# A change to a kernel

A Trainium2 kernel in raw Bass. Each change is traced through the code before it is run; then its result is given, and at the end why.

## The inputs

From the reference program:

~~~python
kernel_name = 'mk_recurrent_d1_jaxref_r8_9edaf7'
_drawn_inputs = setup_inputs
def setup_inputs(seed: int=0):
    np.random.seed(seed)
    _w = jnp.asarray
    def _L0_attn_setup():
        import jax, jax.numpy as jnp
        import numpy as np
        import math
        B, S, D = (1, 256, 512)
        H, KV, HD = (32, 8, 128)
        GROUPS = H // KV
        SYS_LEN, IMG_LEN = (35, 72)
        ENH, SUP = (1.5, 0.5)
        ROPE_BASE = 10000.0
        def _rope_cos_sin(seq_len, dtype):
            inv_freq = 1.0 / ROPE_BASE ** (jnp.arange(0, HD, 2, dtype=jnp.float32) / HD)
            pos = jnp.arange(seq_len, dtype=jnp.float32)
            freqs = pos[:, None] * inv_freq[None, :]
            emb = jnp.concatenate([freqs, freqs], axis=-1)
            return (jnp.cos(emb).astype(dtype), jnp.sin(emb).astype(dtype))
        def _rotate_half(x):
            x1, x2 = (x[..., :HD // 2], x[..., HD // 2:])
            return jnp.concatenate([-x2, x1], axis=-1)
        key = jax.random.key(seed)
        ks = jax.random.split(key, 5)
        scale = 0.02
        return {'hidden_states': jax.random.normal(ks[0], (B, S, D), dtype=jnp.float32), 'wq': jax.random.normal(ks[1], (H * HD, D), dtype=jnp.float32) * scale, 'wk': jax.random.normal(ks[2], (KV * HD, D), dtype=jnp.float32) * scale, 'wv': jax.random.normal(ks[3], (KV * HD, D), dtype=jnp.float32) * scale, 'wo': jax.random.normal(ks[4], (D, H * HD), dtype=jnp.float32) * scale}
    _L0_attn_in = _L0_attn_setup()
    def _L0_ffn_setup():
        import jax, jax.numpy as jnp
        import numpy as np
        LORA_SCALE = 16.0 / jnp.sqrt(16.0)
        TOP_K = 2
        key = jax.random.key(seed)
        k1, k2, k3, k4 = jax.random.split(key, 4)
        B_, S, D, O, E, R = (4, 256, 512, 512, 4, 16)
        x = jax.random.normal(k1, (B_, S, D), dtype=jnp.float32)
        router_w = jax.random.normal(k2, (E, D), dtype=jnp.float32) * 0.02
        A = jax.random.normal(k3, (E, R, D), dtype=jnp.float32) * 0.02
        B = jax.random.normal(k4, (O,), dtype=jnp.float32)
        B = jax.random.normal(k4, (E, O, R), dtype=jnp.float32) * 0.02
        return {'x': x, 'router_w': router_w, 'A': A, 'B': B}
    _L0_ffn_in = _L0_ffn_setup()
    _d = {'L0_attn_hidden_states': _L0_attn_in['hidden_states'], 'L0_attn_wq': _L0_attn_in['wq'], 'L0_attn_wk': _L0_attn_in['wk'], 'L0_attn_wv': _L0_attn_in['wv'], 'L0_attn_wo': _L0_attn_in['wo'], 'L0_ffn_router_w': _L0_ffn_in['router_w'], 'L0_ffn_A': _L0_ffn_in['A'], 'L0_ffn_B': _L0_ffn_in['B']}
    _x0 = _d['L0_attn_hidden_states']
    _d['L0_attn_hidden_states'] = jax.random.normal(jax.random.fold_in(jax.random.key(seed), 1), (8, 256, 512), dtype=_x0.dtype)
    del _x0
    return _d
def setup_inputs(seed=0):
    import zlib
    import numpy as np
    out = dict(_drawn_inputs(seed))
    spreads = {}
    factors = {'L0_attn_wq': 8.0,
     'L0_attn_wk': 8.0,
     'L0_attn_wv': 8.0,
     'L0_attn_wo': 8.0,
     'L0_ffn_router_w': 8.0,
     'L0_ffn_A': 8.0,
     'L0_ffn_B': 8.0}
    for name, (base, spread) in spreads.items():
        noise = np.random.default_rng([zlib.crc32(name.encode()), seed]).standard_normal(out[name].shape)
        drawn = base * np.exp(spread * noise) if base else spread * noise
        out[name] = jnp.asarray(drawn.astype(out[name].dtype))
    for name, factor in factors.items():
        out[name] = (out[name] * factor).astype(out[name].dtype)
    return out
~~~

## The kernel

This version passes the check below. Parts that the changes do not touch are left out, as marked.

~~~python
from contextlib import ExitStack
import numpy as np
import concourse.bass as bass
from concourse import mybir
F32 = mybir.dt.float32
F32R = mybir.dt.float32r
ALU = mybir.AluOpType
ACT = mybir.ActivationFunctionType
AX = mybir.AxisListType
P = 128
BATCHES, SEQ, DM = 8, 256, 512
HEADS, KV_HEADS, HD = 32, 8, 128
GROUP = HEADS // KV_HEADS
EXPERTS, RANK = 4, 16
LORA_SCALE = 16.0 / 16.0 ** 0.5
SYS_LEN, IMG_LEN, ENHANCE, SUPPRESS = 35, 72, 1.5, 0.5
ROPE_BASE = 10000.0
EPS = 1e-5
TOKENS = BATCHES * SEQ
TILES = TOKENS // P
BLOCK = 2 * SEQ
BLOCKS = TOKENS // BLOCK
BLOCK_TILES = BLOCK // P
UNITS = KV_HEADS * BLOCKS
ITEMS = 4 * UNITS
DC = DM // P
ROWS = P + SEQ
MASKED = 3.0e38
WK, WQ, WV, WO = 0, 1, 5, 6
CHUNKS = 10
AR = EXPERTS * RANK + EXPERTS
T_COSQ, T_SINQ, T_COSK, T_SINK, T_MASK, T_RATIO, T_IDENT = 0, 256, 512, 768, 1024, 1280, 1408
T_COLS = 1536
K, H0, H1, H2, H3 = range(5)
KINDS = ["k", "h0", "h1", "h2", "h3"]
BUF = {K: 0, H0: 1, H1: 0, H2: 1, H3: 1}
V, VT0, VT1 = 5, 6, 7
def build(nc, x, w_seq, a_r, b_t, tables, out):
    g_dram = nc.dram_tensor("gate_scratch", (TILES, P, DM), F32).ap()
# ... lines 40 to 42 left out
    with ctx:
        def sb(name, shape, dt=F32, scope=ctx):
            return scope.enter_context(nc.sbuf_tensor(name, shape, dt))
        def pb(name, shape):
            return ctx.enter_context(nc.psum_tensor(name, shape, F32))
        def sem(name):
            return ctx.enter_context(nc.semaphore(name))
# ... lines 50 to 55 left out
        AR_END = TILES * DM - ffn_bytes // 4 + DC * AR
# ... lines 57 to 67 left out
        bT = sb("bT", [EXPERTS * RANK, DM], F32, ffn_scope)
        gm_T = sb("gm_T", [EXPERTS * RANK, BLOCK], F32, ffn_scope)
        silu = sb("silu", [P, 2, DM], F32, ffn_scope)
        ffn_scope.close()
        y_sum = sb("y_sum", [P, TILES, DM])
        w_hi = sb("w_hi", [P, CHUNKS, 512], F32R)
        w_lo = sb("w_lo", [P, CHUNKS, 512], F32R)
# ... lines 75 to 91 left out
        stats = sb("stats", [P, BLOCK_TILES, 6])
        meanvar = sb("meanvar", [P, TILES, 2])
        rstd = sb("rstd", [P, TILES])
        minus_half = sb("minus_half", [P, TILES])
        attn_hi = sb("attn_hi", [P, GROUP, BLOCK], F32R)
        attn_lo = sb("attn_lo", [P, GROUP, BLOCK], F32R)
# ... lines 98 to 106 left out
        landing = [raw[:, 0, :], raw[:, 1, :], v_T[:, :], probs[:, :, :].rearrange("p h k -> p (h k)")[:, 0:512]]
        first_banks = [t_ps[:, 0, :], t_ps[:, 1, :], pv_ps[:, :], o_ps[:, :]]
        tables_in = sem("tables_in")
        x_in = [sem(f"x_in{b}") for b in range(BLOCKS)]
        x0_in = [sem(f"x0_in{t}") for t in range(BLOCK_TILES)]
        ar_in = sem("ar_in")
        bT_in = sem("bT_in")
        stat_done = sem("stat_done")
        aggr_done = sem("aggr_done")
# ... lines 116 to 118 left out
        norm_done = sem("norm_done")
        xpose_done = sem("xpose_done")
        xhi_done = sem("xhi_done")
        xlo_done = sem("xlo_done")
# ... lines 123 to 158 left out
        pT_ready = sem("pT_ready")
        pv_done = sem("pv_done")
        attnhi_done = sem("attnhi_done")
        attn_ready = sem("attn_ready")
        o_done = sem("o_done")
        y_added = sem("y_added")
        y_cleared = sem("y_cleared")
        xg_in = sem("xg_in")
        y_gated = sem("y_gated")
        y_final = sem("y_final")
        out_done = sem("out_done")
        X_FIRST = 2 * BLOCK_TILES
        steps = [("x", t) for t in range(X_FIRST, TILES)]
        for b in range(BLOCKS):
            steps += [("ar", b), ("mt", b)]
        steps += [("route", 0), ("route", 1)]
        for b in range(BLOCKS):
            steps += [("gt", b)] + [("d", BLOCK_TILES * b + t) for t in range(BLOCK_TILES)]
        places = [(0, 0, 3)] + [(0, j, p) for j in (1, 2) for p in (0, 1, 3)]
        places += [(0, 3, 0), (0, 3, 1), (0, 3, 3)]
        places += [(1, 0, 0), (1, 0, 1), (1, 0, 3), (1, 1, 0), (1, 1, 3), (1, 2, 1), (1, 2, 3), (1, 3, 2), (1, 3, 3)]
        for u in range(2, BLOCKS):
            places += [(u, j, p) for j in range(4) for p in ((0, 1, 3), (0, 3), (1, 3), (0, 1, 3))[j]]
        side_plan, through_ps = {}, 0
        for place, (what, i) in zip(places, steps):
            side_plan[place] = (what, i, through_ps)
            through_ps += what != "route"
        assert len(places) >= len(steps)
        SIDE_X = TILES - X_FIRST
        def side_uses(u, j, p):
            return sum(1 for at, (what, _, _) in side_plan.items() if at < (u, j, p) and what != "route")
        def wait_side(eng, uses):
            if uses > SIDE_X:
                eng.wait_ge(side_out, uses - SIDE_X)
            elif uses:
                eng.wait_ge(xlo_done, X_FIRST + uses)
        silu_at = {i: before + 1 - SIDE_X for what, i, before in side_plan.values() if what == "d"}
        def side_at(u, j, p):
            return side_plan.get((u, j, p)) if isinstance(u, int) else None
        block = ctx.enter_context(nc.Block())
        FINAL = UNITS - BLOCKS
        LAST = UNITS - 1
        def slots(eng, u):
            return {c: (4 * u + c if isinstance(u, int) else eng.snap(4 * u + c)) for c in range(-4, 6)}
        def units(eng, u):
            return [u + c if isinstance(u, int) or c == 0 else eng.snap(u + c) for c in range(3)]
        def is_unit(u, n):
            return isinstance(u, int) and u == n
        def value(eng, v):
            return v if isinstance(v, int) else eng.snap(v)
        @block.sync
        def _(sp):
            for t in range(BLOCK_TILES):
                sp.dma_start(x_sb[:, t, :], x_t[t, :, :]).then_inc(x0_in[t], 16)
            for c in range(len(landing)):
                sp.dma_start(landing[c], w_seq[c, :, :]).then_inc(raw_in[c % 2], 16)
            for b in range(1, BLOCKS):
                sp.dma_start(x_sb[:, BLOCK_TILES * b:BLOCK_TILES * (b + 1), :],
                             x_t[BLOCK_TILES * b:BLOCK_TILES * (b + 1), :, :].rearrange("t p d -> p t d"))\
                  .then_inc(x_in[b], 16)
            for c in range(len(landing), WO + 2):
                before = c - len(landing) if c < WO else c - 2
                sp.wait_ge(w_ready[before], 1)
                sp.dma_start(raw[:, c % 2, :], w_seq[c, :, :]).then_inc(raw_in[c % 2], 16)
            sp.wait_ge(xpose_done, -(-AR_END // DM))
            sp.dma_start(ar_raw[:, :, :], a_r).then_inc(ar_in, 16)
            sp.wait_ge(xpose_done, TILES)
            sp.dma_start(bT[:, :], b_t).then_inc(bT_in, 16)
            def load_chunk(g, c):
                before = (c - 2) % CHUNKS
                sp.wait_ge(w_ready[before], value(sp, g + 1 if c >= 2 else g))
                sp.dma_start(raw[:, c % 2, :], w_seq[value(sp, g * CHUNKS + c), :, :]).then_inc(raw_in[c % 2], 16)
            with sp.Fori(0, KV_HEADS - 1) as g:
                for c in range(WO + 2, CHUNKS):
                    load_chunk(g, c)
                g_next = sp.snap(g + 1)
                for c in range(WO + 2):
                    load_chunk(g_next, c)
            for c in range(WO + 2, CHUNKS):
                load_chunk(KV_HEADS - 1, c)
            for r in range(2):
                sp.wait_ge(gate_out[r], 16 * TILES // 2)
            for c in range(CHUNKS - 2, CHUNKS):
                sp.wait_ge(w_ready[c], KV_HEADS)
            with sp.Fori(0, TILES) as t:
                sp.dma_start(raw[:, 0, :], x_t[t, :, :]).then_inc(xg_in, 16)
                sp.dma_start(raw[:, 1, :], g_dram[t, :, :]).then_inc(xg_in, 16)
                sp.wait_ge(y_final, value(sp, t + 1))
                sp.dma_start(out_t[t, :, :], y_sum[:, t, :]).then_inc(out_done, 16)
            sp.wait_ge(out_done, 16 * TILES)
        @block.gpsimd
        def _(pool):
            nc.gpsimd.memset(minus_half[:, :], -0.5).then_inc(half_done, 1)
            nc.gpsimd.memset(zero[:, :], 0.0).then_inc(zero_done, 1)
            pool.wait_ge(half_done, 1)
            pool.wait_ge(zero_done, 1)
            def inverse_std(b):
                s = slice(BLOCK_TILES * b, BLOCK_TILES * (b + 1))
                pool.wait_ge(vareps_done, b + 1)
                nc.gpsimd.tensor_tensor(rstd[:, s], meanvar[:, s, 1], minus_half[:, s], ALU.pow).then_inc(rstd_done, 1)
            def split(g, c):
                r = c % 2
                pool.wait_ge(raw_in[r], value(pool, 16 * (CHUNKS // 2 * g + c // 2 + 1)))
                nc.gpsimd.tensor_tensor(w_hi[:, c, :], raw[:, r, :], zero[:, 0:1].to_broadcast([P, 512]),
                                        ALU.add).then_inc(whi_done, 1)
                pool.wait_ge(whi_done, value(pool, CHUNKS * g + c + 1))
                nc.gpsimd.tensor_tensor(w_lo[:, c, :], raw[:, r, :], w_hi[:, c, :].bitcast(F32),
                                        ALU.subtract).then_inc(w_ready[c], 1)
            def sin_product(kind, count):
                s = T_SINK if kind == K else T_SINQ
                v = rot[:, BUF[kind], :].rearrange("p (b t) -> p b t", b=2)
                pool.wait_ge(rot_done[kind], count)
                nc.gpsimd.tensor_tensor(v, v, tab[:, s:s + SEQ].unsqueeze(1).to_broadcast([P, 2, SEQ]),
                                        ALU.mult).then_inc(sin_done[kind], 1)
            def first_low(c):
                src = landing[c] if c < len(landing) else raw[:, c % 2, :]
                pool.wait_ge(whi_done, c + 1)
                nc.gpsimd.tensor_tensor(w_lo[:, c, :], src, w_hi[:, c, :].bitcast(F32), ALU.subtract)\
                    .then_inc(w_ready[c], 1)
            inverse_std(0)
            for c in range(WQ + 2):
                first_low(c)
            inverse_std(1)
            first_low(WQ + 2)
            pool.wait_ge(tables_in, 16)
            sin_product(K, 1)
            sin_product(H0, 1)
            first_low(WQ + 3)
            sin_product(H1, 1)
            first_low(WV)
            sin_product(H2, 1)
            inverse_std(2)
            inverse_std(3)
            def group(g, g_next):
                u0 = value(pool, 4 * g)
                for i in range(BLOCKS):
                    last = g_next is None and i == BLOCKS - 1
                    own = value(pool, u0 + i + 1)
                    ahead = None if last else value(pool, u0 + i + 2)
                    for j in range(4):
                        if j == 0:
                            sin_product(H3, own)
                        if i == 0 and j == 2:
                            pool.wait_ge(proj_done[VT1], own)
                            split(g, WO)
                            split(g, WO + 1)
                        if j > 0 and not last:
                            sin_product((K, H0)[j - 1] if j < 3 else H1, ahead)
                        if i == 0 and j == 2:
                            split(g, WO + 2)
                            split(g, WO + 3)
                        if j == 3 and not last:
                            sin_product(H2, ahead)
                        if g_next is None:
                            continue
                        used = value(pool, 4 * g + 4) if (i, j) in ((2, 2), (2, 3), (3, 0), (3, 1), (3, 2)) else None
                        if (i, j) == (2, 2):
                            pool.wait_ge(proj_done[K], used)
                            split(g_next, WK)
                        elif (i, j) in ((2, 3), (3, 0), (3, 1)):
                            h = {(2, 3): 0, (3, 0): 1, (3, 1): 2}[i, j]
                            pool.wait_ge(proj_done[H0 + h], used)
                            split(g_next, WQ + h)
                        elif (i, j) == (3, 2):
                            pool.wait_ge(proj_done[H3], used)
                            split(g_next, WQ + 3)
                            pool.wait_ge(proj_done[V], used)
                            split(g_next, WV)
            with pool.Fori(0, KV_HEADS - 1) as g:
                group(g, pool.snap(g + 1))
            group(KV_HEADS - 1, None)
        def three_pass(dst, w, x0):
            for c in range(DC):
                for n, (a, x) in enumerate(((0, xT_hi), (0, xT_lo), (1, xT_hi))):
                    mm = nc.tensor.matmul(dst, w(a, c), x[:, c, bass.ds(x0, BLOCK)], start=(c == 0 and n == 0),
                                          stop=(c == DC - 1 and n == 2))
            return mm
        def turn_x(t, bank):
            nc.tensor.wait_ge(norm_done, t + 1)
            for c in range(DC):
                mm = nc.tensor.transpose(bank[:, c * P:(c + 1) * P], x_sb[:, t, c * P:(c + 1) * P], ident)
            return mm.then_inc(xpose_done, 1)
        def pe_side(u, j, p):
            side = side_at(u, j, p)
            if side is None:
                return
            pe = nc.tensor
# ... lines 346 to 353 left out
            if what == "x":
                pe.wait_ge(norm_done, i + 1)
                for c in range(DC):
                    mm = nc.tensor.transpose(o_ps[:, c * P:(c + 1) * P], x_sb[:, i, c * P:(c + 1) * P], ident)
                mm.then_inc(xpose_done, 1)
            elif what == "ar":
                if i == 0:
                    pe.wait_ge(ar_done, 1)
                    pe.wait_ge(xlo_done, TILES)
                three_pass(o_ps[0:AR, :], lambda w, c: (ar_hi, ar_lo)[w][:, c, :], BLOCK * i).then_inc(side_ps, 1)
            elif what == "mt":
# ... lines 365 to 368 left out
            elif what == "gt":
                if i == 0:
                    pe.wait_ge(gm_done, 1)
                    pe.wait_ge(bT_in, 16)
                for t in range(BLOCK_TILES):
                    mm = nc.tensor.transpose(o_ps[0:EXPERTS * RANK, t * P:(t + 1) * P],
                                             mid[:, t0 + t, 0:EXPERTS * RANK], ident)
                mm.then_inc(side_ps, 1)
            else:
                t = i % BLOCK_TILES
                nc.tensor.matmul(o_ps[:, :], gm_T[:, t * P:(t + 1) * P], bT[:, :], start=True, stop=True)\
                    .then_inc(side_ps, 1)
        def project(kind, bank, chunk, x0, weights):
            nc.tensor.wait_ge(w_ready[chunk], weights)
            three_pass(bank[:, :], lambda w, c: (w_hi, w_lo)[w][:, chunk, c * P:(c + 1) * P], x0)\
                .then_inc(proj_done[kind], 1)
        def scores(b, hp):
            k0, k1 = slice(SEQ * b, SEQ * b + P), slice(SEQ * b, SEQ * b + SEQ)
            for h in range(2):
                head = 2 * hp + h
                nc.tensor.matmul(s_ps[:, h, 0:2 * P].rearrange("p (s k) -> p s k", s=2), q_hi[:, head, k0],
                                 k_parts[:, :, k0], start=True, stop=False)
                nc.tensor.matmul(s_ps[:, h, 0:P], q_lo[:, head, k0], k_hi[:, k0], start=False, stop=True)
                late = slice(SEQ * b + P, SEQ * b + SEQ)
                for n, (a, k) in enumerate(((q_hi, k_hi), (q_hi, k_lo), (q_lo, k_hi))):
                    mm = nc.tensor.matmul(s_ps[:, h, 2 * P:], a[:, head, late], k[:, k1], start=(n == 0), stop=(n == 2))
            mm.then_inc(scores_done, 1)
# ... lines 396 to 408 left out
        def output_tile(at, j, first_tile=False):
            pe = nc.tensor
            b, t = ((j - 3) % 4) // 2, ((j - 3) % 4) % 2
            pe.wait_ge(attn_ready, at(-1 if t == 0 else -2))
            if not first_tile:
                pe.wait_ge(y_added, at(-3))
            rows = slice(SEQ * b + P * t, SEQ * b + P * (t + 1))
            for h in range(GROUP):
                for i, (a, w) in enumerate(((attn_hi, w_hi), (attn_hi, w_lo), (attn_lo, w_hi))):
                    mm = nc.tensor.matmul(o_ps[:, :], a[:, h, rows], w[:, WO + h, :], start=(h == 0 and i == 0),
                                          stop=(h == GROUP - 1 and i == 2))
            mm.then_inc(o_done, 1)
        def pe_unit(u):
            pe = nc.tensor
            first, last = is_unit(u, 0), is_unit(u, LAST)
            c0, c1, c2 = units(pe, u)
            n4 = slots(pe, u)
            x_own = value(pe, (u % BLOCKS) * BLOCK)
            x_next = value(pe, ((u + 1) % BLOCKS) * BLOCK)
            w_own = value(pe, u // BLOCKS + 1)
            w_next = value(pe, (u + 1) // BLOCKS + 1)
            for j in range(4):
                n = n4[j]
                def tile_out():
                    if first and j < 3:
                        return
                    if j == 3:
                        for h in range(GROUP):
                            pe.wait_ge(w_ready[WO + h], w_own)
                    if isinstance(u, int) and u < BLOCKS:
                        wait_side(pe, side_uses(u, j, 2 if j != 2 else 0))
                    output_tile(lambda c: n4[j + c], j, first_tile=first)
                if j == 2:
                    tile_out()
                pe_side(u, j, 0)
                if j == 0:
                    pe.wait_ge(cos_done[H2], c1)
                    pe.wait_ge(cos_done[H1], c1)
                    project(H3, bank_a, WQ + 3, x_own, w_own)
                    pe_side(u, j, 1)
                    project(V, bank_b, WV, x_own, w_own)
                elif j in (1, 2):
# ... lines 451 to 459 left out
                    if not last:
                        if j == 1:
                            if isinstance(u, int) and u < BLOCKS - 1:
                                pe.wait_ge(xlo_done, BLOCK_TILES * (u + 2))
                            project(K, bank_b, WK, x_next, w_next)
                        else:
                            pe.wait_ge(cos_done[K], c2)
                            project(H0, bank_b, WQ, x_next, w_next)
                    pe_side(u, j, 1)
                elif not last:
                    pe.wait_ge(v_ready[1], c1)
                    project(H1, bank_a, WQ + 1, x_next, w_next)
                    pe_side(u, j, 1)
                    pe.wait_ge(cos_done[H0], c2)
                    project(H2, bank_b, WQ + 2, x_next, w_next)
                if j != 2:
                    tile_out()
                if not (first and j == 0):
                    prob_value(lambda c: n4[j + c], j, v_count=c1 if j > 0 else c0, first_items=first and j == 1)
                pe_side(u, j, 2)
                pe.wait_ge(probs_ready, n4[j + 1])
                if not (first and j == 0):
                    pe.wait_ge(pT_ready, n)
                for h in range(2):
# ... lines 484 to 499 left out
        def _(pe):
            pe.wait_ge(tables_in, 16)
            for t in range(BLOCK_TILES):
                turn_x(t, first_banks[t])
            pe.wait_ge(xlo_done, BLOCK_TILES)
            project(K, bank_b, WK, 0, 1)
            project(H0, bank_a, WQ, 0, 1)
            pe.wait_ge(cos_done[K], 1)
            project(H1, bank_b, WQ + 1, 0, 1)
            pe.wait_ge(cos_done[H0], 1)
            project(H2, bank_a, WQ + 2, 0, 1)
            for t in range(BLOCK_TILES, 2 * BLOCK_TILES):
                turn_x(t, first_banks[t % BLOCK_TILES])
            for kind in (K, H0, H1):
                pe.wait_ge(q_ready[kind], 1)
            scores(0, 0)
            for u in range(BLOCKS):
                pe_unit(u)
            with pe.Fori(BLOCKS, LAST) as u:
                pe_unit(u)
            pe_unit(LAST)
            n = 4 * UNITS
            for m in range(n, n + 3):
                output_tile(lambda c: m + c, m % 4)
                if m == n:
                    prob_value(lambda c: m + c, 0, v_count=UNITS)
        def x_high(t, bank):
            nc.scalar.wait_ge(xpose_done, t + 1)
            nc.scalar.activation(xT_hi[:, :, t * P:(t + 1) * P], bank.rearrange("p (c t) -> p c t", c=DC),
                                 ACT.Copy).then_inc(xhi_done, 1)
        def store_silu(t):
            nc.scalar.wait_ge(side_out, silu_at[t])
            nc.scalar.dma_start(g_dram[t, :, :], silu[:, t % 2, :]).then_inc(gate_out[t % 2], 16)
        def act_side(u, j, p):
            side = side_at(u, j, p)
            if side is None:
                return
            act = nc.scalar
            what, i, before = side
            if what == "x":
                x_high(i, o_ps[:, :])
            elif what == "ar":
                act.wait_ge(side_ps, before + 1 - SIDE_X)
                nc.scalar.activation(mid_T[:, :], o_ps[0:AR, :], ACT.Copy).then_inc(side_out, 1)
            elif what == "route" and i == 1:
                act.wait_ge(gate_shift, 1)
                nc.scalar.activation(gate[:, :, :], gate[:, :, :], ACT.Exp).then_inc(gate_exp, 1)
            elif what == "gt":
                act.wait_ge(side_ps, before + 1 - SIDE_X)
                nc.scalar.activation(gm_T[:, :], o_ps[0:EXPERTS * RANK, :], ACT.Copy).then_inc(side_out, 1)
            elif what == "d":
                if i >= 1:
                    store_silu(i - 1)
                act.wait_ge(side_ps, before + 1 - SIDE_X)
                if i >= 2:
                    act.wait_ge(gate_out[i % 2], 16 * (i // 2))
                nc.scalar.activation(silu[:, i % 2, :], o_ps[:, :], ACT.Tanh).then_inc(tanh_done, 1)
        def swap_halves(kind, bank, count, before, before_count):
            act = nc.scalar
            act.wait_ge(proj_done[kind], count)
            if before is not None:
                act.wait_ge(sum_done[before], before_count)
            r = rot[:, BUF[kind], :]
            half = HD // 2
            nc.scalar.activation(r[0:half, :], bank[half:HD, :], ACT.Copy)
            nc.scalar.activation(r[half:HD, :], bank[0:half, :], ACT.Copy).then_inc(rot_done[kind], 1)
        def q_high(kind, count, used):
            act = nc.scalar
            act.wait_ge(sum_done[kind], count)
            if used is not None:
                act.wait_ge(scores_done, used)
            nc.scalar.activation(q_hi[:, kind - H0, :], cosx[:, BUF[kind], :], ACT.Copy).then_inc(qhi_done[kind], 1)
        def k_high(b, count, used):
            act = nc.scalar
            act.wait_ge(sum_done[K], count)
            if used is not None:
                act.wait_ge(scores_done, used)
            s = slice(SEQ * b, SEQ * (b + 1))
            nc.scalar.activation(k_hi[:, s], k_full[:, s], ACT.Copy).then_inc((qhi_done[K], khi1_done)[b], 1)
        def v_high(b, count, used):
            act = nc.scalar
            act.wait_ge(proj_done[VT0 + b], count)
            if used is not None:
                act.wait_ge(pv_done, used)
            nc.scalar.activation(v_hi[:, 2 * b:2 * b + 2, :], bank_a[:, 0:SEQ].rearrange("p (k d) -> p k d", k=2),
                                 ACT.Copy).then_inc(vhi_done[b], 1)
        def attn_high(n, j, old=None):
            act = nc.scalar
            i = (j - 1) % 4
            act.wait_ge(pv_done, n)
            if old is not None:
                act.wait_ge(o_done, old)
            nc.scalar.activation(attn_hi[:, 2 * (i % 2):2 * (i % 2) + 2, SEQ * (i // 2):SEQ * (i // 2 + 1)],
                                 pv_ps[:, :].rearrange("p (h q) -> p h q", h=2), ACT.Copy).then_inc(attnhi_done, 1)
        def act_unit(u):
            act = nc.scalar
            first, last = is_unit(u, 0), is_unit(u, LAST)
            c0, c1, c2 = units(act, u)
            n4 = slots(act, u)
            for j in range(4):
                n = n4[j]
                act.wait_ge(scores_done, n4[j + 1])
                if first and j == 0:
                    act.wait_ge(w_ready[WQ + 2], 1)
                else:
                    act.wait_ge(pT_ps, n)
                nc.scalar.activation(probs[:, :, 0:P], s_ps[:, :, P:2 * P], ACT.Copy).then_inc(hilo_done, 1)
                act_side(u, j, 0)
                if j == 0:
                    q_high(H2, c1, None if first else n4[0])
                    swap_halves(H3, bank_a, c1, H2, c1)
                    act_side(u, j, 1)
                elif j == 1:
                    v_high(0, c1, None if first else n4[-2])
                elif j == 2 and not last:
                    k_high(0, c2, n4[2])
# ... lines 616 to 628 left out
                if j == 0:
                    act.wait_ge(proj_done[V], c1)
                    if not first:
                        act.wait_ge(proj_done[VT1], c0)
                    nc.scalar.activation(v_T[:, :], bank_b[:, :], ACT.Copy).then_inc(vT_done, 1)
                    q_high(H3, c1, None if first else n4[0])
                elif j == 1 and not last:
                    swap_halves(K, bank_b, c2, H1, c1)
                    act_side(u, j, 1)
                elif j == 2:
                    v_high(1, c1, None if first else n4[0])
                    if not last:
                        swap_halves(H0, bank_b, c2, H3, c1)
                        act_side(u, j, 1)
                elif j == 3 and not last:
                    swap_halves(H2, bank_b, c2, H0, c2)
                    q_high(H1, c2, n4[3])
                if not (first and j == 0):
                    attn_high(n, j, None if first else n4[(-3, -2, -2, 0)[j]])
                act_side(u, j, 2)
                act.wait_ge(pT_ps, n4[j + 1])
                if not (first and j == 0):
                    act.wait_ge(pv_done, n)
                nc.scalar.activation(pT_hi[:, :, :], t_ps[:, :, 0:ROWS], ACT.Copy).then_inc(pThi_done, 1)
                act_side(u, j, 3)
                if isinstance(u, int) and (u, j) == (BLOCKS - 1, 3):
                    store_silu(TILES - 1)
        @block.scalar
        def _(act):
            nc.scalar.dma_start(tab[:, :], tables).then_inc(tables_in, 16)
            def first_high(c):
                src = landing[c] if c < len(landing) else raw[:, c % 2, :]
                nc.scalar.activation(w_hi[:, c, :], src, ACT.Copy).then_inc(whi_done, 1)
            for i in range(2):
                act.wait_ge(raw_in[i], 32)
            for c in range(WQ + 2):
                first_high(c)
            for t in range(BLOCK_TILES):
                x_high(t, first_banks[t])
            first_high(WQ + 2)
            swap_halves(K, bank_b, 1, None, None)
            act.wait_ge(raw_in[0], 48)
            first_high(WQ + 3)
            swap_halves(H0, bank_a, 1, None, None)
            k_high(0, 1, None)
            act.wait_ge(raw_in[1], 48)
            first_high(WV)
            q_high(H0, 1, None)
            swap_halves(H1, bank_b, 1, K, 1)
            q_high(H1, 1, None)
            swap_halves(H2, bank_a, 1, H0, 1)
            for t in range(BLOCK_TILES, 2 * BLOCK_TILES):
                x_high(t, first_banks[t % BLOCK_TILES])
            k_high(1, 1, None)
            for u in range(BLOCKS):
                act_unit(u)
            with act.Fori(BLOCKS, LAST) as u:
                act_unit(u)
            act_unit(LAST)
            attn_high(4 * UNITS, 0)
        def statistics(b):
            dve = nc.vector
            if b:
                dve.wait_ge(x_in[b], 16)
            s = slice(BLOCK_TILES * b, BLOCK_TILES * (b + 1))
            for i in range(BLOCK_TILES):
                if b == 0:
                    dve.wait_ge(x0_in[i], 16)
                ins = nc.vector.bn_stats(stats[:, i, :], x_sb[:, BLOCK_TILES * b + i, :])
            ins.then_inc(stat_done, 1)
            dve.wait_ge(stat_done, b + 1)
            for i in range(BLOCK_TILES):
                ins = nc.vector.bn_aggr(meanvar[:, BLOCK_TILES * b + i, :], stats[:, i, :])
            ins.then_inc(aggr_done, 1)
            dve.wait_ge(aggr_done, b + 1)
            nc.vector.tensor_scalar(meanvar[:, s, 1], meanvar[:, s, 1], EPS, None, ALU.add).then_inc(vareps_done, 1)
        def normalise(b):
            nc.vector.wait_ge(rstd_done, b + 1)
            for t in range(BLOCK_TILES * b, BLOCK_TILES * (b + 1)):
                nc.vector.tensor_scalar(x_sb[:, t, :], x_sb[:, t, :], meanvar[:, t, 0:1], rstd[:, t:t + 1],
                                        ALU.subtract, ALU.mult).then_inc(norm_done, 1)
        def x_low(t, bank):
            s = slice(t * P, (t + 1) * P)
            nc.vector.wait_ge(xhi_done, t + 1)
            return nc.vector.tensor_tensor(xT_lo[:, :, s], bank.rearrange("p (c t) -> p c t", c=DC),
                                           xT_hi[:, :, s].bitcast(F32), ALU.subtract).then_inc(xlo_done, 1)
        def split_ar():
            dve = nc.vector
            dve.wait_ge(ar_in, 16)
            nc.vector.tensor_copy(ar_hi[:, :, :], ar_raw[:, :, :]).then_inc(arhi_done, 1)
            dve.wait_ge(arhi_done, 1)
            nc.vector.tensor_tensor(ar_lo[:, :, :], ar_raw[:, :, :], ar_hi[:, :, :].bitcast(F32), ALU.subtract)\
                .then_inc(ar_done, 1)
        def dve_side(u, j, p):
            side = side_at(u, j, p)
            if side is None:
                return
            dve = nc.vector
            what, i, before = side
            if what == "x":
                x_low(i, o_ps[:, :])
            elif what == "mt":
                dve.wait_ge(side_ps, before + 1 - SIDE_X)
                nc.vector.tensor_copy(mid[:, BLOCK_TILES * i:BLOCK_TILES * (i + 1), :],
                                      o_ps[:, 0:BLOCK_TILES * AR].rearrange("p (t r) -> p t r", r=AR))\
                    .then_inc(side_out, 1)
            elif what == "route":
                dve.wait_ge(side_out, before - SIDE_X)
                (route_choose, route_weigh)[i]()
            elif what == "d":
                dve.wait_ge(tanh_done, i + 1)
                nc.vector.scalar_tensor_tensor(out=silu[:, i % 2, :], in0=silu[:, i % 2, :], scalar=1.0,
                                               in1=o_ps[:, :], op0=ALU.add, op1=ALU.mult).then_inc(side_out, 1)
        wide = lambda v: v.unsqueeze(2).to_broadcast([P, TILES, EXPERTS])
        gate_steps = [0]
        def link(ins):
            gate_steps[0] += 1
            ins.then_inc(gate_step, 1)
            nc.vector.wait_ge(gate_step, gate_steps[0])
# ... lines 748 to 771 left out
        def route_weigh():
            tt, ts = nc.vector.tensor_tensor, nc.vector.tensor_scalar
            nc.vector.wait_ge(gate_exp, 1)
            link(tt(gate[:, :, :], gate[:, :, :], keep[:, :, :], ALU.mult))
            link(nc.vector.tensor_reduce(gsum[:, :], gate[:, :, :], AX.X, ALU.add))
            link(nc.vector.reciprocal(gsum[:, :], gsum[:, :]))
            link(ts(gsum[:, :], gsum[:, :], LORA_SCALE / 2, None, ALU.mult))
            link(tt(gate[:, :, :], gate[:, :, :], wide(gsum[:, :]), ALU.mult))
            for e in range(EXPERTS):
                m = mid[:, :, RANK * e:RANK * (e + 1)]
                ins = tt(m, m, gate[:, :, e].unsqueeze(2).to_broadcast([P, TILES, RANK]), ALU.mult)
            ins.then_inc(gm_done, 1)
        def cos_product(kind, bank, count, old=None, old_count=None):
            s = T_COSK if kind == K else T_COSQ
            if old is not None:
                nc.vector.wait_ge(q_ready[old], old_count)
            nc.vector.wait_ge(rot_done[kind], count)
            nc.vector.tensor_tensor(cosx[:, BUF[kind], :].rearrange("p (b t) -> p b t", b=2),
                                    bank[:, :].rearrange("p (b t) -> p b t", b=2),
                                    tab[:, s:s + SEQ].unsqueeze(1).to_broadcast([P, 2, SEQ]),
                                    ALU.mult).then_inc(cos_done[kind], 1)
        def rotate(kind, count):
            nc.vector.wait_ge(sin_done[kind], count)
            nc.vector.wait_ge(cos_done[kind], count)
            dst = k_full[:, :] if kind == K else cosx[:, BUF[kind], :]
            nc.vector.tensor_tensor(dst, cosx[:, BUF[kind], :], rot[:, BUF[kind], :], ALU.add)\
                .then_inc(sum_done[kind], 1)
        def q_low(kind, count):
            nc.vector.wait_ge(qhi_done[kind], count)
            h = kind - H0
            nc.vector.tensor_tensor(q_lo[:, h, :], cosx[:, BUF[kind], :], q_hi[:, h, :].bitcast(F32), ALU.subtract)\
                .then_inc(q_ready[kind], 1)
        def k_low(b, count):
            nc.vector.wait_ge((qhi_done[K], khi1_done)[b], count)
            s = slice(SEQ * b, SEQ * (b + 1))
            nc.vector.tensor_tensor(k_lo[:, s], k_full[:, s], k_hi[:, s].bitcast(F32), ALU.subtract)\
                .then_inc((q_ready[K], k1_ready)[b], 1)
        def v_low(b, count):
            nc.vector.wait_ge(vhi_done[b], count)
            nc.vector.tensor_tensor(v_lo[:, 2 * b:2 * b + 2, :], bank_a[:, 0:SEQ].rearrange("p (k d) -> p k d", k=2),
                                    v_hi[:, 2 * b:2 * b + 2, :].bitcast(F32), ALU.subtract).then_inc(v_ready[b], 1)
        def attn_low(n, j):
            i = (j - 1) % 4
            nc.vector.wait_ge(attnhi_done, n)
            s = (slice(None), slice(2 * (i % 2), 2 * (i % 2) + 2), slice(SEQ * (i // 2), SEQ * (i // 2 + 1)))
            nc.vector.tensor_tensor(attn_lo[s], pv_ps[:, :].rearrange("p (h q) -> p h q", h=2),
                                    attn_hi[s].bitcast(F32), ALU.subtract).then_inc(attn_ready, 1)
        def turned_low(n):
            nc.vector.wait_ge(pThi_done, n)
            nc.vector.tensor_tensor(pT_lo[:, :, :], t_ps[:, :, 0:ROWS], pT_hi[:, :, :].bitcast(F32),
                                    ALU.subtract).then_inc(pT_ready, 1)
# ... lines 823 to 837 left out
        def dve_unit(u, final_from=4):
            dve = nc.vector
            first, last = is_unit(u, 0), is_unit(u, LAST)
            c0, c1, c2 = units(dve, u)
            n4 = slots(dve, u)
            tiles = [value(dve, (4 * u + (j + TILES - 3)) % TILES) for j in range(4)]
            for j in range(4):
                n = n4[j]
                def tile_in():
                    if not (first and j < 3):
                        add_tile(lambda c: n4[j + c], tiles[j], n4[j] - 3 - 4 * FINAL if j >= final_from else None,
                                 start=isinstance(u, int) and u < BLOCKS)
                if not (first and j <= 1):
                    attn_low(n4[j - 1], j - 1)
                dve.wait_ge(hilo_done, n4[j + 1])
                early = probs[:, :, 0:P]
                nc.vector.tensor_tensor(early, s_ps[:, :, 0:P], early, ALU.add).then_inc(early_done, 1)
                def masked(h, qt):
                    s = slice(P * qt, P * qt + P * (qt + 1))
                    i = 2 * h + qt
                    return nc.vector.tensor_tensor_reduce(
                        out=probs[:, h, s], in0=(probs[:, h, 0:P], s_ps[:, h, 2 * P:])[qt],
                        in1=tab[:, T_MASK + P * (1 - qt):T_MASK + SEQ], scale=1.0, scalar=MASKED,
                        op0=ALU.add, op1=ALU.min, accum_out=row_min[:, i:i + 1])
                masked(0, 1)
                dve.wait_ge(early_done, n4[j + 1])
                nc.vector.tensor_tensor(early, early, tab[:, T_RATIO:T_RATIO + P].unsqueeze(1).to_broadcast([P, 2, P]),
                                        ALU.mult).then_inc(ratio_done, 1)
                masked(1, 1)
                dve.wait_ge(tables_in, 16)
                dve.wait_ge(ratio_done, n4[j + 1])
                masked(0, 0)
                ins = masked(1, 0)
                ins.then_inc(masked_done, 1)
                dve_side(u, j, 0)
                if j == 0:
                    q_low(H2, c1)
                elif j == 2 and not last:
                    k_low(0, c2)
                elif j == 3 and not last:
                    q_low(H0, c2)
                if not (first and j == 0):
                    turned_low(n)
                if j == 1:
                    v_low(0, c1)
                elif j == 0:
                    if first:
                        statistics(3)
                    cos_product(H3, bank_a, c1, H2, c1)
                    dve_side(u, j, 1)
                    rotate(H3, c1)
                elif j == 3 and not last:
                    k_low(1, c2)
                    cos_product(H1, bank_a, c2)
                    dve_side(u, j, 1)
                    rotate(H1, c2)
                dve.wait_ge(exp_done, n4[j + 1])
                nc.vector.reciprocal(row_inv[:, :], row_sum[:, :]).then_inc(inv_done, 1)
                dve.wait_ge(inv_done, n4[j + 1])
                for h in range(2):
                    for qt in range(2):
                        s = probs[:, h, P * qt:P * qt + P * (qt + 1)]
                        i = 2 * h + qt
                        ins = nc.vector.tensor_scalar(s, s, row_inv[:, i:i + 1], None, ALU.mult)
                ins.then_inc(probs_ready, 1)
                if j == 0:
                    q_low(H3, c1)
                    if first:
                        normalise(2)
                elif j == 1:
                    if not last:
                        cos_product(K, bank_b, c2, H1, c1)
                        dve_side(u, j, 1)
                        rotate(K, c2)
                    if first:
                        normalise(3)
                elif j == 2:
                    tile_in()
                    v_low(1, c1)
                    if not last:
                        cos_product(H0, bank_b, c2, H3, c1)
                        dve_side(u, j, 1)
                        rotate(H0, c2)
                elif not last:
                    cos_product(H2, bank_b, c2, H0, c2)
                    q_low(H1, c2)
                    rotate(H2, c2)
                if j != 2:
                    tile_in()
                dve_side(u, j, 2)
                dve_side(u, j, 3)
                if first and j == 2:
                    split_ar()
        @block.vector
        def _(dve):
            statistics(0)
            normalise(0)
            for t in range(BLOCK_TILES):
                x_low(t, first_banks[t])
            statistics(1)
            cos_product(K, bank_b, 1)
            normalise(1)
            cos_product(H0, bank_a, 1)
            rotate(K, 1)
            rotate(H0, 1)
            k_low(0, 1)
            q_low(H0, 1)
            cos_product(H1, bank_b, 1)
            rotate(H1, 1)
            q_low(H1, 1)
            cos_product(H2, bank_a, 1)
            rotate(H2, 1)
            for t in range(BLOCK_TILES, 2 * BLOCK_TILES):
                x_low(t, first_banks[t % BLOCK_TILES])
            k_low(1, 1)
            statistics(2)
            for u in range(BLOCKS):
                dve_unit(u)
            for i in range(2):
                dve.wait_ge(gate_out[i], 16 * TILES // 2)
            nc.vector.memset(y_sum[:, TILES - 3:TILES, :], 0.0).then_inc(y_cleared, 1)
            dve.wait_ge(y_cleared, 1)
            with dve.Fori(BLOCKS, FINAL) as u:
                dve_unit(u)
            dve_unit(FINAL, final_from=3)
            with dve.Fori(FINAL + 1, LAST) as u:
                dve_unit(u, final_from=0)
            dve_unit(LAST, final_from=0)
            n = 4 * UNITS
            attn_low(n - 1, 3)
            turned_low(n)
            for n in range(n, n + 3):
                if n == 4 * UNITS:
                    attn_low(n, 0)
                add_tile(lambda c: n + c, (n - 3) % TILES, n - 3 - 4 * FINAL)
def kernel(**inputs):
    import concourse.bacc as bacc
    from concourse.bass_utils import run_bass_kernel_spmd
    f32 = np.float32
    x = np.ascontiguousarray(inputs["L0_attn_hidden_states"]).reshape(TOKENS, DM)
    turn = lambda w: np.asarray(w).reshape(KV_HEADS, -1, HD, DC, P).transpose(0, 1, 4, 3, 2).reshape(KV_HEADS, -1, P, 512)
    wo = np.asarray(inputs["L0_attn_wo"]).T.reshape(KV_HEADS, GROUP, HD, DM)
    w_seq = np.ascontiguousarray(np.concatenate(
        [turn(inputs["L0_attn_wk"]), turn(inputs["L0_attn_wq"]), turn(inputs["L0_attn_wv"]), wo], axis=1)
        .reshape(KV_HEADS * CHUNKS, P, 512))
    ar = np.concatenate([np.asarray(inputs["L0_ffn_A"]).reshape(EXPERTS * RANK, DM),
                         np.asarray(inputs["L0_ffn_router_w"])], axis=0)
    a_r = np.ascontiguousarray(ar.reshape(AR, DC, P).transpose(2, 1, 0))
    b_t = np.ascontiguousarray(np.asarray(inputs["L0_ffn_B"]).transpose(0, 2, 1).reshape(EXPERTS * RANK, DM))
    inv_freq = (f32(1.0) / f32(ROPE_BASE) ** (np.arange(0, HD, 2, dtype=f32) / f32(HD))).astype(f32)
    pos = np.arange(SEQ)
# ... lines 989 to 996 left out
    tables = np.concatenate([cos, sin, cos * fold, sin * fold, mask, ratio, np.eye(P)], axis=1).astype(f32)
    arrays = {"x": x, "w_seq": w_seq, "a_r": a_r, "b_t": b_t, "tables": np.ascontiguousarray(tables)}
    nc = bacc.Bacc("TRN2", target_bir_lowering=False, num_devices=1)
    args = [nc.dram_tensor(name, a.shape, mybir.dt.from_np(a.dtype), kind="ExternalInput").ap()
            for name, a in arrays.items()]
    out = nc.dram_tensor("out", (TOKENS, DM), F32, kind="ExternalOutput").ap()
# ... lines 1003 to 1006 left out
~~~

## The check

Each version is built for the chip and then run in the instruction-level simulator with its race detector on. The run must end, and the outputs must be finite and agree with the reference within bounds. A version can fail by a data race, a semaphore race, a deadlock, NaN or inf, wrong values, a read of memory that it has not written, or a refusal by the build. The simulator fills memory that was never written with NaN and refuses most reads of bytes that still belong to an earlier tile.

## Change 1, to the kernel above

~~~diff
--- before.py
+++ after.py
@@ -174,11 +174,11 @@
         steps += [("route", 0), ("route", 1)]
         for b in range(BLOCKS):
             steps += [("gt", b)] + [("d", BLOCK_TILES * b + t) for t in range(BLOCK_TILES)]
-        places = [(0, 0, 3)] + [(0, j, p) for j in (1, 2) for p in (0, 1, 3)]
-        places += [(0, 3, 0), (0, 3, 1), (0, 3, 3)]
-        places += [(1, 0, 0), (1, 0, 1), (1, 0, 3), (1, 1, 0), (1, 1, 3), (1, 2, 1), (1, 2, 3), (1, 3, 2), (1, 3, 3)]
-        for u in range(2, BLOCKS):
-            places += [(u, j, p) for j in range(4) for p in ((0, 1, 3), (0, 3), (1, 3), (0, 1, 3))[j]]
+        places = [(0, 1, 3)] + [(0, j, p) for j in (2, 3) for p in (0, 1, 3)]
+        places += [(1, j, p) for j in range(4) for p in ((0, 1, 3), (0, 3), (1, 3), (0, 1, 3))[j]]
+        places += [(2, 0, 2), (2, 0, 3), (2, 1, 0), (2, 1, 2), (2, 1, 3), (2, 2, 1), (2, 2, 3)]
+        places += [(2, 3, p) for p in range(4)] + [(3, 0, p) for p in range(4)]
+        places += [(3, 1, 0), (3, 1, 3), (3, 2, 1), (3, 2, 3), (3, 3, 0), (3, 3, 1)]
         side_plan, through_ps = {}, 0
         for place, (what, i) in zip(places, steps):
             side_plan[place] = (what, i, through_ps)
@@ -222,8 +222,6 @@
                 sp.dma_start(raw[:, c % 2, :], w_seq[c, :, :]).then_inc(raw_in[c % 2], 16)
             sp.wait_ge(xpose_done, -(-AR_END // DM))
             sp.dma_start(ar_raw[:, :, :], a_r).then_inc(ar_in, 16)
-            sp.wait_ge(xpose_done, TILES)
-            sp.dma_start(bT[:, :], b_t).then_inc(bT_in, 16)
             def load_chunk(g, c):
                 before = (c - 2) % CHUNKS
                 sp.wait_ge(w_ready[before], value(sp, g + 1 if c >= 2 else g))
@@ -287,8 +285,6 @@
             sin_product(H1, 1)
             first_low(WV)
             sin_product(H2, 1)
-            inverse_std(2)
-            inverse_std(3)
             def group(g, g_next):
                 u0 = value(pool, 4 * g)
                 for i in range(BLOCKS):
@@ -304,6 +300,8 @@
                             split(g, WO + 1)
                         if j > 0 and not last:
                             sin_product((K, H0)[j - 1] if j < 3 else H1, ahead)
+                        if is_unit(g, 0) and i == 0 and j < 2:
+                            inverse_std(2 + j)
                         if i == 0 and j == 2:
                             split(g, WO + 2)
                             split(g, WO + 3)
@@ -324,7 +322,8 @@
                             split(g_next, WQ + 3)
                             pool.wait_ge(proj_done[V], used)
                             split(g_next, WV)
-            with pool.Fori(0, KV_HEADS - 1) as g:
+            group(0, 1)
+            with pool.Fori(1, KV_HEADS - 1) as g:
                 group(g, pool.snap(g + 1))
             group(KV_HEADS - 1, None)
         def three_pass(dst, w, x0):
@@ -538,6 +537,9 @@
             what, i, before = side
             if what == "x":
                 x_high(i, o_ps[:, :])
+                if i == TILES - 1:
+                    nc.scalar.wait_ge(xpose_done, TILES)
+                    nc.scalar.dma_start(bT[:, :], b_t).then_inc(bT_in, 16)
             elif what == "ar":
                 act.wait_ge(side_ps, before + 1 - SIDE_X)
                 nc.scalar.activation(mid_T[:, :], o_ps[0:AR, :], ACT.Copy).then_inc(side_out, 1)
@@ -659,13 +661,14 @@
             def first_high(c):
                 src = landing[c] if c < len(landing) else raw[:, c % 2, :]
                 nc.scalar.activation(w_hi[:, c, :], src, ACT.Copy).then_inc(whi_done, 1)
+            x_high(0, first_banks[0])
             for i in range(2):
                 act.wait_ge(raw_in[i], 32)
-            for c in range(WQ + 2):
+            first_high(WK)
+            for t in range(1, BLOCK_TILES):
+                x_high(t, first_banks[t])
+            for c in range(WQ, WQ + 3):
                 first_high(c)
-            for t in range(BLOCK_TILES):
-                x_high(t, first_banks[t])
-            first_high(WQ + 2)
             swap_halves(K, bank_b, 1, None, None)
             act.wait_ge(raw_in[0], 48)
             first_high(WQ + 3)
@@ -872,6 +875,9 @@
                 dve_side(u, j, 0)
                 if j == 0:
                     q_low(H2, c1)
+                    if first:
+                        for t in range(BLOCK_TILES, 2 * BLOCK_TILES):
+                            x_low(t, first_banks[t % BLOCK_TILES])
                 elif j == 2 and not last:
                     k_low(0, c2)
                 elif j == 3 and not last:
@@ -881,8 +887,6 @@
                 if j == 1:
                     v_low(0, c1)
                 elif j == 0:
-                    if first:
-                        statistics(3)
                     cos_product(H3, bank_a, c1, H2, c1)
                     dve_side(u, j, 1)
                     rotate(H3, c1)
@@ -903,16 +907,20 @@
                 if j == 0:
                     q_low(H3, c1)
                     if first:
-                        normalise(2)
+                        k_low(1, 1)
+                        statistics(2)
                 elif j == 1:
                     if not last:
                         cos_product(K, bank_b, c2, H1, c1)
                         dve_side(u, j, 1)
                         rotate(K, c2)
                     if first:
-                        normalise(3)
+                        normalise(2)
+                        statistics(3)
                 elif j == 2:
                     tile_in()
+                    if first:
+                        normalise(3)
                     v_low(1, c1)
                     if not last:
                         cos_product(H0, bank_b, c2, H3, c1)
@@ -926,7 +934,7 @@
                     tile_in()
                 dve_side(u, j, 2)
                 dve_side(u, j, 3)
-                if first and j == 2:
+                if first and j == 3:
                     split_ar()
         @block.vector
         def _(dve):
@@ -947,10 +955,6 @@
             q_low(H1, 1)
             cos_product(H2, bank_a, 1)
             rotate(H2, 1)
-            for t in range(BLOCK_TILES, 2 * BLOCK_TILES):
-                x_low(t, first_banks[t % BLOCK_TILES])
-            k_low(1, 1)
-            statistics(2)
             for u in range(BLOCKS):
                 dve_unit(u)
             for i in range(2):
~~~

### Trace

1. Hunks in diff order.
 - `places`: moves the side jobs (all through `o_ps`) to new (unit, j, p) points.
 - SP: drops the `xpose_done` >= TILES wait and the `bT` load.
 - Pool: `inverse_std(2)` and `(3)` leave the preamble for `group(0, 1)`, j = 0 and 1; group 0 is unrolled and the Fori starts at 1.
 - ACT `x`: the `bT` load is issued after `x_high(15)`.
 - ACT preamble: `x_high(0..3)` and `first_high` are reordered.
 - DVE: `x_low(4..7)`, `k_low(1, 1)`, `statistics(2)` and `(3)`, `normalise(2)` and `(3)` and `split_ar` move within unit 0; the preamble loses the first three.

2. Count of places: 1+6=7, +10=17, +7=24, +4+4=32, +6=38. Steps: 8 x, 8 ar/mt, 2 route, 20 gt/d = 38. The assert holds. Assignment:
 - x8 (0,1,3); x9, x10, x11 at (0,2,0/1/3); x12, x13, x14 at (0,3,0/1/3); x15 (1,0,0).
 - ar0 (1,0,1), mt0 (1,0,3), ar1 (1,1,0), mt1 (1,1,3), ar2 (1,2,1), mt2 (1,2,3), ar3 (1,3,0), mt3 (1,3,1).
 - route0 (1,3,3), route1 (2,0,2), gt0 (2,0,3), d0 to d2 (2,1,0/2/3), d3 (2,2,1), gt1 (2,2,3), d4 to d7 (2,3,0..3).
 - gt2 (3,0,0), d8 to d10 (3,0,1..3), d11 (3,1,0), gt3 (3,1,3), d12, d13 (3,2,1/3), d14, d15 (3,3,0/1).

3. ACT preamble: does `x_high(0)` in front of every `first_high` close a cycle? It needs `xpose_done` 1, so `norm_done` 1, so `rstd_done` 1 from `inverse_std(0)`, Pool's first job after its memsets. PE also needs `tables_in`, whose DMA ACT issues first. None of these needs `whi_done`. The chunk order is still 0,1,2,3,4,5, so `whi_done >= c + 1` still means chunk c. The `raw_in` waits of 32 on both semaphores precede chunk 0 and cover all four landings.

4. `x_low(4..7)` now runs in DVE unit 0, j=0. Can PE overwrite t_ps, pv_ps or o_ps first? In `pe_unit(0)` j=0 PE writes `bank_a` and `bank_b`, skips `tile_out` and `prob_value`, then executes `pe.wait_ge(probs_ready, n4[j + 1])` with value 1. That increment sits on a later DVE instruction than the `x_low` calls, and the Trainium skill's PSUM page calls the VectorE queue strict FIFO. Several completion waits (`exp_done`, `inv_done`) lie in between. pv_ps is first used at j=1, after `xlo_done` >= 8. o_ps is next written by x8 at (0,1,3), past `xlo_done` 8 too.

5. Can those `x_low` calls hang? They need `xhi_done` 8; ACT runs `x_high(4..7)` before `act_unit(0)`, and PE turns tiles 4 to 7 before `scores(0, 0)`. `normalise(1)` is still in the DVE preamble. PE's `xlo_done` >= 8 at unit 0 j=1 is met by DVE j=0. At unit 1 j=1 it needs 12, met by x11 at (0,2,3); at unit 2 j=1 it needs 16, met by x15 at (1,0,0).

6. `k_low(1, 1)` at DVE j=0: `rotate(K, 2)` rewrites `k_full` at j=1, behind its own wait for `cos_done[K]` 2, whose increment sits on a later DVE instruction than `k_low(1, 1)`; and `k_low(1, 1)` itself waits for `khi1_done`, which `k_high(1, 1)` raises. The first score with b=1 is item 2, issued in PE's j=1. The wait on `k1_ready` is left out (pe_unit is partly omitted), but `probs_ready` 2, waited on at j=1, follows `k_low` on DVE.

7. Statistics chain against Pool. Pool j=0: `sin_product(H3, 1)`, then `inverse_std(2)` waits `vareps_done` 3. DVE reaches `statistics(2)` after `q_low(H3)`, which needs `rotate(H3)`, which needs that same `sin_product`, already done. Pool j=1: `sin_product(K, 2)` precedes `inverse_std(3)`; DVE j=1: `rotate(K, 2)`, `normalise(2)` (`rstd_done` 3, available), `statistics(3)`, giving `vareps_done` 4. DVE j=2: `normalise(3)` waits `rstd_done` 4. No cycle, and `rstd_done` stays in order. In the Fori `is_unit(g, 0)` is false, and 0 + Fori(1,7) + 7 covers eight groups.

8. x jobs. x8 at (0,1,3) needs `norm_done` 9; `normalise(2)` stands in DVE j=1 ahead of `dve_side(u, j, 3)`, and needs only earlier PE work. x12 at (0,3,0) needs `norm_done` 13, from j=2. `wait_side` gives x9 `xlo_done` 9 and x15 `xlo_done` 15. `tile_out` at (0,3) sees `side_uses` 6, so `xlo_done` 14, met by x13 at (0,3,1). Each of these has its ACT and DVE call at the same relative place; ACT's p=1 for j=3 is left out, as act_unit is partly omitted.

9. SP. Would the removed wait have mattered? x15 is now in unit 1, while (0,3) needs `w_ready[WO + 3]`, whose chunk SP loads afterwards; keeping the wait would have stalled. `load_chunk` still waits on `w_ready[before]`, that of the chunk which used its half of `raw` before. `bT` from ACT is behind `xpose_done` 16, so no transpose still reads an x_sb tile lying in the shared bytes. PE's `bT_in` 16 is waited on at gt0, unit 2; ACT issued the load at (1,0,0).

10. `split_ar` now ends (0,3), after the x14 side job. Before the change tiles 8 to 14 sat at (0,0,3) and j=1, 2, so it likewise followed x14. `ar_hi` and `ar_lo` therefore still land after tiles 8 to 14 are turned. ar0 waits `ar_done` and `xlo_done` 16 at (1,0,1), both already attainable.

11. Does y_sum, which takes the bytes freed by `ffn_scope.close()`, overwrite FFN buffers still in use? Tile t is first added at slot t+3. The exact layout is partly left out, but `AR_END` places the FFN bytes at the tail, `ar_raw` first; bT, gm_T and silu close the region. With silu in tiles 14–15, gm_T in 13 and bT in 12, tile 12 is added at (3,3), after d15 at p=1. gt3 stays at (3,1,3) and d15 at (3,3,1), the old places. gt2 moves from (2,3,3) to (3,0,0), before tile 9's `tile_in` at the end of (3,0). The ar pieces, at the front of the tail, are dead after (1,3,0); route1 ends at (2,0), where only tile 5 is added. About 4500–5000 floats of FFN begin in tile 6 or so. No overlap appears.

12. p=2 jobs with PE work are new: d1, d6, d9. After `tile_out` at j != 2, o_ps holds tile 4u + j - 3, so d must wait for its add. DVE runs `tile_in` before `dve_side(u, j, 2)`, ACT runs p=2 after `attn_high`, and PE runs p=2 after `prob_value`, so the order agrees without a cycle. The `y_added` wait of `pe_side` is among the omitted lines and cannot be checked. The next `tile_out` is guarded: `side_uses` counts these places.

13. silu slots: d2 at (2,1,3) first does `store_silu(1)`, waiting for `side_out` of d1, which DVE finishes at p=2; then `gate_out[0]` >= 16 from `store_silu(0)`, issued at d1. d3 needs `gate_out[1]` 16, issued at d2. d15 follows the same pattern, and `store_silu(15)` stays at (3,3). Routes: `side_out` >= 8 is met by mt3; `gate_shift` precedes route1.

14. Forecast: no printed line shows a cycle or unordered access. The riskiest new access is DVE's late read of t_ps and o_ps by `x_low(4..7)`, closed by `pe.wait_ge(probs_ready, n4[j + 1])`. The residual doubt is the omitted `y_added` wait for p=2. The version is expected to pass.

Verdict before the run: it passes the check (chance of passing: 80 in 100).

### Result

The version passed the check.

## Why change 1 passed

A near version deadlocked:

~~~text
DeadlockException: Deadlock detected!
simulate(): machine quiescent with 17 timeline(s) still parked — deadlock:
  core 0 I-251: parked on SemWait { wait: SyncWait { sync_type: semaphore, id: 131, ant_name: Some("raw_in0"), wait_mode: sem_ge_imm, wait_value: Some(80), wait_reg: None }, receive_overhead_ns: 35 }
  core 0 I-2651: parked on SemWait { wait: SyncWait { sync_type: semaphore, id: 170, ant_name: Some("sum_done_h1"), wait_mode: sem_ge_imm, wait_value: Some(2), wait_reg: None }, receive_overhead_ns: 4 }
[cut]
~~~

From that version to this one:

~~~diff
--- before.py
+++ after.py
@@ -223,6 +223,4 @@
             sp.wait_ge(xpose_done, -(-AR_END // DM))
             sp.dma_start(ar_raw[:, :, :], a_r).then_inc(ar_in, 16)
-            sp.wait_ge(xpose_done, TILES)
-            sp.dma_start(bT[:, :], b_t).then_inc(bT_in, 16)
             def load_chunk(g, c):
                 before = (c - 2) % CHUNKS
@@ -540,4 +538,7 @@
             if what == "x":
                 x_high(i, o_ps[:, :])
+                if i == TILES - 1:
+                    nc.scalar.wait_ge(xpose_done, TILES)
+                    nc.scalar.dma_start(bT[:, :], b_t).then_inc(bT_in, 16)
             elif what == "ar":
                 act.wait_ge(side_ps, before + 1 - SIDE_X)
~~~

The weak point is the cycle that moving tile 15's transpose to (1,0,0) could form with the load of `bT`. The PE reaches (1,0,0) only after unit 0, and at (0,3) `tile_out` waits for `w_ready[WO + h]`, including chunks 8 and 9. SP loads those chunks only after its preamble.

The near version kept `sp.wait_ge(xpose_done, TILES)` in that preamble. SP then waited for 16 transposes before loading chunk 8. Pool's `split(g, WO + 2)` waits for `raw_in[0]` at 16 * (0 + 4 + 1) = 80, which is the printed `raw_in0` wait. Pool could not go on to `sin_product(H1, 2)`, so `rotate(H1, 2)` never raised `sum_done` for H1 to 2. The parked `sum_done_h1` wait is likely ACT's `q_high(H1, c2, n4[3])`; the message does not name the instruction. The PE held the sixteenth transpose behind chunk 8.

The passing version issues the load from ACT, after `x_high(15)` and its wait for 16, so SP feeds chunks 8 and 9 freely. The starting kernel kept the SP wait safely because x15 sat at (0,3,0), ahead of that `tile_out`. The rule comes from the code: an in-order queue must not wait for work that lies behind its own later loads.

On a chip. No chip run of this version is shown, and a pass in the simulator leaves that open.

The trace in hindsight. The forecast was right. Step 9 decided it: it saw that x15 in unit 1 lies behind `w_ready[WO + 3]`, "whose chunk SP loads afterwards", and that the kept wait "would have stalled", which is the near version's deadlock. Step 1's aside that the side jobs go "all through `o_ps`" is false for the route jobs: `through_ps += what != "route"` leaves both out, and the printed `route_weigh` does not touch `o_ps`; nothing in the forecast rests on it. Step 6 relied on unprinted lines for the score issue and the `k1_ready` wait, step 8 for ACT's p=1 at j=3, step 11 on a guessed buffer layout, and step 12 on the omitted `y_added` wait. The passing run settles these for the simulator only.

To carry over. When work is moved later on one engine, find every other queue that waits for its count, and check that nothing queued behind that wait is needed before the moved work can run.
